# A change to a kernel

A Trainium2 kernel in raw Bass. Each change is traced through the code before it is run; then its result is given, and at the end why.

## The inputs

From the reference program:

~~~python
kernel_name = 'mk_conv_seq_d2_conv_nchw128_r4_f4dc82'
~~~

The reference program's inputs, by name, type and shape:

~~~text
x: float32 [32, 32, 16, 16]
L0_conv_ln1_w: float32 [32]
L0_conv_ln2_w: float32 [32]
L0_conv_dw_w: float32 [16, 1, 3, 3]
L0_conv_dw_b: float32 [16]
L0_conv_qkvl_w: float32 [32, 16, 1, 1]
L0_conv_qkvl_b: float32 [32]
L0_conv_fc1_w: float32 [128, 32, 1, 1]
L0_conv_fc1_b: float32 [128]
L0_conv_pos_w: float32 [128, 1, 3, 3]
L0_conv_pos_b: float32 [128]
L0_conv_fc2_w: float32 [32, 128, 1, 1]
L0_conv_fc2_b: float32 [32]
L1_conv_Wq: float32 [32, 32]
L1_conv_bq: float32 [32]
L1_conv_Wk: float32 [32, 32]
L1_conv_bk: float32 [32]
L1_conv_Wv: float32 [32, 32]
L1_conv_bv: float32 [32]
~~~

## The kernel

This version passes the check below. Parts that the changes do not touch are left out, as marked.

~~~python
from contextlib import ExitStack
import concourse.bass as bass
from concourse import mybir
ALU = mybir.AluOpType
ACT = mybir.ActivationFunctionType
F32 = mybir.dt.float32
AX_X = mybir.AxisListType.X
P = 128
C = 32
G = P // C
B = 32
SIDE = 16
NPIX = SIDE * SIDE
HALVES = 2
SLOTS = B // G
CHUNKS = SLOTS // 2
BANK = 512
C2, C4 = C // 2, C // 4
HID = 128
ROW = SIDE + 1
ROWS = SIDE + 2
IMAGE = ROWS * ROW
INNER = ROW + 1
CLASSES = 4
POOLED = NPIX // 4
QK = 2 * G * C4
LN_EPS = 1e-5
PROBS = 4
TAPS = [(dy, dx) for dy in (-1, 0, 1) for dx in (-1, 0, 1)]
CENTRE = 4
TAP_ORDER = [4, 0, 1, 2, 3, 5, 6, 7, 8]
LOW = (0, 1, 2, 3)
HIGH = (4, 5, 6, 7)
ON_DVE = 0
ON_PE = (1, 2, 3)
PIXEL_ORDER = (1, 2, 0, 3)
UNIT_ROWS = 2 * SIDE + 2
UNIT_STEPS = 2 * 9
def columns(sizes):
    at, out = 0, {}
    for name, n in sizes:
        out[name] = (at, at + n)
        at += n
    return out, at
FIRST_COLS, FIRST_N = columns([("centre", C), ("mean", C), ("ln1_w", 1), ("ln2_w", 1)])
SECOND_COLS, SECOND_N = columns([
# ... lines 47 to 49 left out
THIRD_COLS, THIRD_N = columns([
# ... lines 51 to 53 left out
def quadrant(q):
    return slice(C * q, C * (q + 1))
def rotated(g, t):
    return (g + t) % G
def build(nc, x_in, first_in, second_in, third_in, out):
    with ExitStack() as ctx:
        def sb(name, shape):
            return ctx.enter_context(nc.sbuf_tensor(name, shape, F32))
        def sem(name):
            return ctx.enter_context(nc.semaphore(name))
        ps = ctx.enter_context(nc.psum_tensor("ps", [P, 8, BANK], F32))
# ... lines 65 to 87 left out
        X = sb("X", [P, CHUNKS, BANK])
        v_tok = sb("v_tok", [P, SLOTS, 2 * P])
# ... lines 90 to 93 left out
        def c1(name):
            return first[:, FIRST_COLS[name][0]:FIRST_COLS[name][1]]
        def c2(name):
            return second[:, SECOND_COLS[name][0]:SECOND_COLS[name][1]]
        def c3(name):
            return third[:, THIRD_COLS[name][0]:THIRD_COLS[name][1]]
        def slot(buf, s):
            return buf[:, s // 2, (s % 2) * NPIX:(s % 2 + 1) * NPIX]
        def slots(ap):
            return ap.rearrange("p (t n) -> p t n", n=NPIX)
        def in_rows(ap):
            return ap.rearrange("p (y s) -> p y s", s=SIDE)
        def padded(buf, first, n, tap):
            dy, dx = TAPS[tap]
            off = first * IMAGE + INNER + dy * ROW + dx
            return buf[:, off:off + n * IMAGE].rearrange("p (i y s) -> p i y s", i=n, s=ROW)[:, :, 0:SIDE, 0:SIDE]
        def inside(images, tap):
            dy, dx = TAPS[tap]
            return images[:, :, max(0, -dy):SIDE - max(0, dy), max(0, -dx):SIDE - max(0, dx)]
        def pixels(ap):
            return ap.rearrange("p (i y s) -> p i y s", y=SIDE, s=SIDE)
        def h_first(k, g):
            return (G * k + g) * 2
        def two(banks):
            lo, hi = banks
            return ps[:, lo:hi + 1:hi - lo, :]
        def pair(banks, k):
            return two(banks[2 * (k % 2):2 * (k % 2) + 2])[:, :, 0:NPIX]
        def acc_buf(k, g):
            return acc[:, G * (ON_PE.index(k) % 2) + g, :]
        def unit_buf(lo, hi):
            return unit[:, lo:hi, :].rearrange("p u (t n) -> p u t n", t=2)[:, :, :, 0:NPIX]
        def turn_of(k):
            return PIXEL_ORDER.index(k)
        def slot_turn(s):
            return 2 * turn_of(s // 2) + s % 2
# ... lines 130 to 144 left out
        fc1_done, hid_gelu, conv_done, conv_gelu, unit_step, unit_gelu, fc2_done, X_ready = (
            sem("fc1_done"), sem("hid_gelu"), sem("conv_done"), sem("conv_gelu"), sem("unit_step"), sem("unit_gelu"), sem("fc2_done"), sem("X_ready"))
        qk_of_pair, qk_of_slot, q_ready, k_ready, v_proj, v_ready = (
            sem("qk_of_pair"), sem("qk_of_slot"), sem("q_ready"), sem("k_ready"), sem("v_proj"), sem("v_ready"))
        scores_done, max_ready, exp_done, v_scaled, av_done, y_ready, stored = (
            sem("scores_done"), sem("max_ready"), sem("exp_done"), sem("v_scaled"), sem("av_done"),
            sem("y_ready"), sem("stored"))
        dve_chain, sums_inverted, last_v_scaled = sem("dve_chain"), sem("sums_inverted"), sem("last_v_scaled")
        block = ctx.enter_context(nc.Block())
        @block.sync
        def _(sp):
            def load(k):
                sp.dma_start(x[:, k, :], x_in[:, k * BANK:(k + 1) * BANK]).then_inc(x_loaded[k], 16)
            load(0)
            load(1)
            sp.dma_start(second[:, :], second_in).then_inc(second_loaded, 16)
            load(2)
            load(3)
            sp.dma_start(third[:, :], third_in).then_inc(third_loaded, 16)
            for k in PIXEL_ORDER[:-1]:
                sp.wait_ge(y_ready, 2 * turn_of(k) + 2)
                sp.dma_start(out[:, k * BANK:(k + 1) * BANK], m[:, k, :]).then_inc(stored, 16)
            for s in range(SLOTS - 2, SLOTS):
                sp.wait_ge(y_ready, s + 1)
                sp.dma_start(out[:, s * NPIX:(s + 1) * NPIX], slot(m, s)).then_inc(stored, 16)
            sp.wait_ge(stored, 16 * (CHUNKS + 1))
        @block.gpsimd
        def _(pool):
            pool.memset(eps_col[:, :], LN_EPS).then_inc(eps_set, 1)
            images = hpad[:, h_first(ON_DVE, 0) * IMAGE:(h_first(ON_DVE, G) + 1) * IMAGE]
            rows = images[:, 0:2 * G * IMAGE].rearrange("p (i y s) -> p i y s", i=2 * G, s=ROW)
            below = images[:, IMAGE - ROW:IMAGE - ROW + 2 * G * IMAGE].rearrange("p (i c) -> p i c", i=2 * G)
            pool.memset(images[:, 0:ROW], 0.0).then_inc(unit_border_zeroed, 1)
            pool.memset(below[:, :, 0:2 * ROW], 0.0).then_inc(unit_border_zeroed, 1)
            pool.memset(rows[:, :, 1:SIDE + 1, 0:1], 0.0).then_inc(unit_border_zeroed, 1)
            pool.memset(kf[:, :, :], 0.0).then_inc(kf_zeroed, 1)
            pool.memset(att_blocks[:, :, :], 0.0).then_inc(blocks_zeroed, 1)
            pool.wait_ge(second_loaded, 16)
            pool.tensor_copy(mix_w[:, :, :], c2("keep").unsqueeze(1).to_broadcast([P, SLOTS, C])
                             ).then_inc(mix_preset, 1)
            def scale_values(s):
                pool.wait_ge(sums_inverted, slot_turn(s) + 1)
                v = v_tok[:, s, :].rearrange("p (n c) -> p n c", c=C)
                pool.tensor_tensor(v, v, row_inv[:, s, :].unsqueeze(2).to_broadcast([P, 2 * G, C]), ALU.mult
                                   ).then_inc(v_scaled, 1)
            for k in PIXEL_ORDER:
                scale_values(2 * k)
                if k != PIXEL_ORDER[-1]:
                    scale_values(2 * k + 1)
        @block.tensor
        def _(pe):
            def centre(ln, k, banks):
                for t in range(2):
                    s = 2 * k + t
                    for g in range(G):
                        last = pe.matmul(ps[quadrant(rotated(g, s)), banks[s % 4], 0:NPIX], c1("centre")[quadrant(g), :],
                                         slot((x, res1)[ln], s)[quadrant(g), :], start=True, stop=True)
                last.then_inc(centred[ln], 1)
            def variance(ln, k, banks):
                pe.wait_ge(squared[ln], k + 1)
                for t in range(2):
                    s = 2 * k + t
                    for g in range(G):
                        q = rotated(g, s)
                        last = pe.matmul(ps[quadrant(g), banks[s % 4], 0:NPIX], c1("mean")[quadrant(q), :],
                                         slot(swapped, s)[quadrant(q), :], start=True, stop=True)
                last.then_inc(var_ready[ln], 1)
            def qk(H, bank):
                for a in range(2):
                    k = 2 * H + a
                    pe.wait_ge(parity_split, CLASSES * (k + 1))
                    for cl in range(CLASSES):
                        at = (a * CLASSES + cl) * QK
                        last = pe.matmul(ps[:, bank, at:at + QK], parity[:, k, cl * P:(cl + 1) * P],
                                         c2("qk_w"), start=True, stop=True)
                last.then_inc(qk_proj, 1)
            def attn_conv_taps(H, lo, hi, banks):
                for i in range(lo, hi):
                    tap = TAP_ORDER[i]
                    for t in range(G):
                        s = G * H + t
                        for g in range(G):
                            last = pe.matmul(inside(pixels(ps[quadrant(rotated(g, s)), banks[t], 0:NPIX]), tap),
                                             c2("attn_taps")[quadrant(g), tap * C:(tap + 1) * C],
                                             inside(padded(npad[quadrant(g), :], s, 1, tap), tap),
                                             start=i == 0, stop=i == 8)
                if hi == 9:
                    last.then_inc(attn_conv, 1)
            def pool_queries(H, bank):
                pe.wait_ge(qk_gelu, H + 1)
                q_cols = qk_tok[:, H, :].rearrange("p (a k w d) -> p a k w d", a=2, k=CLASSES, w=2)
                for cl in range(CLASSES):
                    last = pe.matmul(ps[:, bank, 0:QK], c2("pool")[:, cl * P:(cl + 1) * P],
                                     q_cols[:, :, cl, 0, :], start=cl == 0, stop=cl == CLASSES - 1)
                last.then_inc(q_pooled, 1)
            def channel_scores(H, banks):
                pe.wait_ge(k_pooled, H + 1)
                pe.wait_ge(q_scaled, H + 1)
                for half in range(2):
                    rows = slice(POOLED * half, POOLED * (half + 1))
                    for a in range(2):
                        for g in range(G):
                            q = rotated(g, 2 * a + half)
                            last = pe.matmul(ps[quadrant(q), banks[half], a * C4:(a + 1) * C4],
                                             kf[rows, 2 * H + a, quadrant(g)],
                                             qf[rows, 2 * H + a, g * C4:(g + 1) * C4], start=True, stop=True)
                last.then_inc(att_scores, 1)
            def turn(H, bank):
                pe.wait_ge(att_placed, H + 1)
                for t in range(G):
                    for q in range(G):
                        last = pe.matmul(ps[quadrant(q), bank, t * C4:(t + 1) * C4],
                                         att_blocks[quadrant(q), H, t * C:(t + 1) * C],
                                         c2("ident")[quadrant(q), :], start=True, stop=True)
                last.then_inc(att_turned, 1)
            def mix(H, banks):
                pe.wait_ge(mix_ready, H + 1)
                pe.wait_ge(attn_gelu, 2 * H + 2)
                for t in range(G):
                    s = G * H + t
                    for g in range(G):
                        q = rotated(g, s)
                        last = pe.matmul(ps[quadrant(g), banks[t], 0:NPIX], mix_w[quadrant(q), s, :],
                                         slot(swapped, s)[quadrant(q), :],
                                         start=True, stop=True)
                last.then_inc(mixed, 1)
            def fc1(k, g, bank):
                pe.matmul(ps[:, bank, :], c3("fc1_w")[quadrant(g), :], m[quadrant(g), k, :],
                          start=True, stop=True).then_inc(fc1_done, 1)
            def fc1_all(k, banks):
                pe.wait_ge(normed[1], k + 1)
                for g in range(G):
                    fc1(k, g, banks[g])
            def conv_taps(k, lo, hi, banks, groups=range(G)):
                for i in range(lo, hi):
                    tap = TAP_ORDER[i]
                    for g in groups:
                        for r in range(G):
                            last = pe.matmul(inside(pixels(ps[quadrant(rotated(r, g)), banks[g], :]), tap),
                                             c3("taps")[quadrant(r), tap * C:(tap + 1) * C],
                                             inside(padded(hpad[quadrant(r), :], h_first(k, g), 2, tap), tap),
                                             start=i == 0, stop=i == 8)
                if hi == 9:
                    last.then_inc(conv_done, 1)
            def fc2_hidden(k, bank):
                for g in range(G):
                    pe.matmul(ps[quadrant(g), bank, :], c3("fc2_w"), padded(hpad, h_first(k, g), 2, CENTRE),
                              start=True, stop=False)
            def fc2_hidden_slots(k, banks):
                for t in range(2):
                    for g in range(G):
                        pe.matmul(ps[quadrant(g), banks[t], 0:NPIX], c3("fc2_w"),
                                  padded(hpad, h_first(k, g) + t, 1, CENTRE), start=True, stop=False)
            def fc2_conv_slots(k, banks):
                pe.wait_ge(conv_gelu, G * (ON_PE.index(k) + 1))
                for t in range(2):
                    for g in range(G):
                        last = pe.matmul(ps[quadrant(g), banks[t], 0:NPIX], c3("fc2_rot")[:, g * C:(g + 1) * C],
                                         acc_buf(k, g)[:, t * NPIX:(t + 1) * NPIX], start=False, stop=True)
                    last.then_inc(fc2_done, 1)
            def fc2_conv(k, bank):
                for g in range(G):
                    pe.wait_ge(conv_gelu, G * ON_PE.index(k) + g + 1)
                    last = pe.matmul(ps[quadrant(g), bank, :], c3("fc2_rot")[:, g * C:(g + 1) * C], acc_buf(k, g),
                                     start=False, stop=True)
                last.then_inc(fc2_done, 1)
            def fc2_units(k, bank):
                for g in range(G):
                    pe.wait_ge(unit_gelu, g // 2 + 1)
                    last = pe.matmul(ps[quadrant(g), bank, :], c3("fc2_w"), unit_buf(g, g + 1)[:, 0, :, :],
                                     start=False, stop=True)
                last.then_inc(fc2_done, 1)
            def project(w, s, bank, half=0):
                for g in range(G):
                    last = pe.matmul(ps[quadrant(rotated(g, s)), bank, half * NPIX:(half + 1) * NPIX],
                                     c3(w)[quadrant(g), :], slot(X, s)[quadrant(g), :],
                                     start=True, stop=True)
                return last
            def queries_and_keys(k, banks):
                pe.wait_ge(X_ready, turn_of(k) + 1)
                for half, w in enumerate(("wk", "wq")):
                    for t in range(2):
                        last = project(w, 2 * k + t, banks[t], half)
                last.then_inc(qk_of_pair, 1)
            def query_and_key(s, bank):
                pe.wait_ge(X_ready, 3 if s < 2 else s - 2)
                project("wk", s, bank, 0)
                project("wq", s, bank, 1).then_inc(qk_of_slot, 1)
            def values(k, bank):
                pe.wait_ge(X_ready, turn_of(k) + 1)
                for t in range(2):
                    for jt in range(2):
                        at = (2 * t + jt) * P
                        last = pe.matmul(ps[:, bank, at:at + P], X[:, k, at:at + P], c3("wv"), start=True, stop=True)
                last.then_inc(v_proj, 1)
            def scores(s, quadrants, banks):
                for jt in range(2):
                    for q in quadrants:
                        last = pe.matmul(ps[:, banks[q], jt * NPIX:(jt + 1) * NPIX],
                                         slot(swapped, s)[quadrant(q), jt * P:(jt + 1) * P],
                                         slot(rstd, s)[quadrant(q), :], start=True, stop=True)
                last.then_inc(scores_done, 1)
            def weighted_values(s, bank):
                if s < SLOTS - 1:
                    pe.wait_ge(v_scaled, slot_turn(s) + 1)
                for jt in range(2):
                    if s == SLOTS - 1:
                        pe.wait_ge(last_v_scaled, jt + 1)
                    for g in range(G):
                        at = jt * P + g * C
                        last = pe.matmul(ps[quadrant(g), bank, 0:NPIX], v_tok[:, s, at:at + C],
                                         prob[:, G * (slot_turn(s) % PROBS) + g, jt * NPIX:(jt + 1) * NPIX],
                                         start=jt == 0, stop=jt == 1)
                last.then_inc(av_done, 1)
            pe.wait_ge(first_loaded, 16)
            pe.wait_ge(x_loaded[0], 16)
            centre(0, 0, LOW)
            pe.wait_ge(x_loaded[1], 16)
            centre(0, 1, LOW)
            variance(0, 0, LOW)
            variance(0, 1, LOW)
            pe.wait_ge(x_loaded[2], 16)
            centre(0, 2, HIGH)
            pe.wait_ge(x_loaded[3], 16)
            centre(0, 3, HIGH)
            variance(0, 2, HIGH)
            variance(0, 3, HIGH)
            pe.wait_ge(second_loaded, 16)
            pe.wait_ge(normed[0], 4)
            attn_conv_taps(0, 0, 1, LOW)
            pe.wait_ge(log_ready[0], 3)
            qk(0, 4)
            attn_conv_taps(0, 1, 4, LOW)
            pool_queries(0, 5)
            attn_conv_taps(0, 4, 6, LOW)
            pe.wait_ge(kf_zeroed, 1)
            pe.wait_ge(log_ready[0], 4)
            channel_scores(0, (6, 7))
            attn_conv_taps(0, 6, 9, LOW)
            qk(1, 4)
            turn(0, 5)
            pe.wait_ge(attn_gelu, 2)
            mix(0, LOW)
            pool_queries(1, 6)
            pe.wait_ge(res1_ready, 1)
            centre(1, 0, LOW)
            pe.wait_ge(res1_ready, 2)
            centre(1, 1, LOW)
            channel_scores(1, (5, 7))
            variance(1, 0, LOW)
            variance(1, 1, LOW)
            pe.wait_ge(att_shifted, 2)
            attn_conv_taps(1, 0, 3, HIGH)
            pe.wait_ge(log_ready[1], 1)
            turn(1, 0)
            attn_conv_taps(1, 3, 5, HIGH)
            pe.wait_ge(third_loaded, 16)
            pe.wait_ge(log_ready[1], 2)
            pe.wait_ge(mix_ready, 2)
            fc1_all(0, LOW)
            attn_conv_taps(1, 5, 7, HIGH)
            pe.wait_ge(normed[1], 2)
            pe.wait_ge(hid_gelu, 1)
            fc1(1, 0, 0)
            fc1(1, 1, 1)
            attn_conv_taps(1, 7, 8, HIGH)
            pe.wait_ge(hid_gelu, 2)
            fc1(1, 2, 2)
            fc1(1, 3, 3)
            attn_conv_taps(1, 8, 9, HIGH)
            pe.wait_ge(hid_gelu, 4)
            conv_taps(1, 0, 1, LOW)
            pe.wait_ge(attn_gelu, 4)
            mix(1, HIGH)
            conv_taps(1, 1, 3, LOW)
            pe.wait_ge(res1_ready, 3)
            centre(1, 2, HIGH)
            pe.wait_ge(res1_ready, 4)
            centre(1, 3, HIGH)
            conv_taps(1, 3, 4, LOW)
            variance(1, 2, HIGH)
            variance(1, 3, HIGH)
            conv_taps(1, 4, 7, LOW)
            pe.wait_ge(log_ready[1], 4)
            pe.wait_ge(normed[1], 3)
            for g in range(G):
                fc1(2, g, HIGH[g])
            conv_taps(1, 7, 9, LOW)
            pe.wait_ge(hid_gelu, 6)
            conv_taps(2, 0, 1, HIGH)
            pe.wait_ge(normed[1], 4)
            pe.wait_ge(conv_gelu, 2)
            fc1(3, 0, 0)
            fc1(3, 1, 1)
            pe.wait_ge(conv_gelu, 4)
            fc1(3, 2, 2)
            fc1(3, 3, 3)
            pe.wait_ge(hid_gelu, 7)
            fc2_hidden(1, 0)
            fc2_conv(1, 0)
            conv_taps(2, 1, 2, HIGH)
            pe.wait_ge(hid_gelu, 8)
            queries_and_keys(1, (1, 2))
            conv_taps(2, 2, 3, HIGH)
            pe.wait_ge(q_ready, 2)
            pe.wait_ge(k_ready, 2)
            scores(2, range(G), LOW)
            conv_taps(2, 3, 6, HIGH)
            pe.wait_ge(exp_done, 2)
            scores(3, (0, 1), LOW)
            conv_taps(2, 6, 7, HIGH)
            pe.wait_ge(exp_done, 4)
            scores(3, (2, 3), LOW)
            conv_taps(2, 7, 8, HIGH)
            pe.wait_ge(exp_done, 5)
            values(1, 0)
            conv_taps(2, 8, 9, HIGH)
            pe.wait_ge(exp_done, 8)
            conv_taps(3, 0, 1, LOW, (1, 2, 3))
            pe.wait_ge(v_ready, 1)
            conv_taps(3, 0, 1, LOW, (0,))
            conv_taps(3, 1, 2, LOW)
            pe.wait_ge(conv_gelu, 5)
            fc2_hidden(2, 4)
            pe.wait_ge(conv_gelu, 6)
            weighted_values(2, 5)
            fc2_conv(2, 4)
            weighted_values(3, 6)
            pe.wait_ge(y_ready, 1)
            queries_and_keys(2, (7, 5))
            conv_taps(3, 2, 3, LOW)
            pe.wait_ge(q_ready, 4)
            pe.wait_ge(k_ready, 4)
            pe.wait_ge(y_ready, 2)
            scores(4, range(G), HIGH)
            conv_taps(3, 3, 6, LOW)
            pe.wait_ge(exp_done, 10)
            scores(5, (0, 1), HIGH)
            conv_taps(3, 6, 7, LOW)
            pe.wait_ge(exp_done, 12)
            scores(5, (2, 3), HIGH)
            conv_taps(3, 7, 8, LOW)
            pe.wait_ge(exp_done, 13)
            fc2_hidden(0, 4)
            fc2_units(0, 4)
            conv_taps(3, 8, 9, LOW)
            pe.wait_ge(exp_done, 14)
            values(2, 5)
            pe.wait_ge(exp_done, 15)
            query_and_key(0, 6)
            pe.wait_ge(conv_gelu, 9)
            values(0, 0)
            pe.wait_ge(exp_done, 16)
            pe.wait_ge(q_ready, 5)
            pe.wait_ge(k_ready, 5)
            scores(0, range(G), HIGH)
            pe.wait_ge(conv_gelu, 10)
            query_and_key(1, 1)
            pe.wait_ge(v_ready, 3)
            weighted_values(4, 0)
            pe.wait_ge(conv_gelu, 12)
            fc2_hidden_slots(3, (2, 3))
            fc2_conv_slots(3, (2, 3))
            pe.wait_ge(q_ready, 6)
            pe.wait_ge(k_ready, 6)
            pe.wait_ge(exp_done, 18)
            scores(1, (0, 1), HIGH)
            query_and_key(6, 2)
            query_and_key(7, 3)
            weighted_values(5, 1)
            pe.wait_ge(exp_done, 20)
            scores(1, (2, 3), HIGH)
            pe.wait_ge(y_ready, 4)
            pe.wait_ge(q_ready, 8)
            pe.wait_ge(k_ready, 8)
            scores(6, range(G), LOW)
            pe.wait_ge(exp_done, 24)
            scores(7, range(G), HIGH)
            pe.wait_ge(exp_done, 25)
            values(3, 0)
            pe.wait_ge(exp_done, 26)
            weighted_values(0, 1)
            pe.wait_ge(exp_done, 27)
            weighted_values(1, 2)
            pe.wait_ge(exp_done, 7 * G)
            weighted_values(6, 3)
            pe.wait_ge(exp_done, 8 * G - 2)
            weighted_values(7, 0)
        @block.scalar
        def _(act):
            def square(ln, k, banks):
                act.wait_ge(centred[ln], k + 1)
                act.activation(slots(swapped[:, k, :]), pair(banks, k), ACT.Square
                               ).then_inc(squared[ln], 1)
            def inverse_root(ln, k, banks):
                act.wait_ge(var_ready[ln], k + 1)
                act.activation(slots(rstd[:, k, :]), pair(banks, k), ACT.Ln, bias=eps_col[:, :]
                               ).then_inc(log_ready[ln], 1)
                act.wait_ge(log_ready[ln], k + 1)
                act.activation(rstd[:, k, :], rstd[:, k, :], ACT.Exp, scale=-0.5).then_inc(rstd_ready[ln], 1)
            def qk_act(H, bank):
                act.wait_ge(qk_proj, H + 1)
                act.activation(qk_tok[:, H, :], ps[:, bank, :], ACT.Gelu).then_inc(qk_gelu, 1)
            def scale_queries(H, bank):
                act.wait_ge(q_pooled, H + 1)
                act.activation(qf[:, 2 * H:2 * H + 2, :], ps[:, bank, 0:QK].rearrange("p (a d) -> p a d", a=2),
                               ACT.Copy, scale=1.0 / 9.0).then_inc(q_scaled, 1)
            def channel_exp(H):
                act.wait_ge(att_shifted, H + 1)
                act.activation(att[:, H, :], att[:, H, :], ACT.Exp).then_inc(att_exp, 1)
            def attn_act(k, banks):
                act.wait_ge(attn_conv, k // 2 + 1)
                act.activation(slots(swapped[:, k, :]), pair(banks, k), ACT.Gelu,
                               bias=c2("attn_b")).then_inc(attn_gelu, 1)
            def hidden(k, g, banks):
                act.wait_ge(fc1_done, G * k + g + 2)
                act.activation(padded(hpad, h_first(k, g), 4, CENTRE),
                               two(banks).rearrange("p g (t y s) -> p (g t) y s", t=2, s=SIDE),
                               ACT.Gelu, bias=c3("fc1_b")).then_inc(hid_gelu, 1)
            def conv_act(k, banks):
                act.wait_ge(conv_done, ON_PE.index(k) + 1)
                if ON_PE.index(k) >= 2:
                    act.wait_ge(fc2_done, ON_PE.index(k) - 1)
                for g in range(G):
                    act.activation(acc_buf(k, g), ps[:, banks[g], :], ACT.Gelu, bias=c3("pos_b")[:, g:g + 1]
                                   ).then_inc(conv_gelu, 1)
            def unit_act(g):
                act.wait_ge(unit_step, UNIT_STEPS * (g // 2 + 1))
                both = unit_buf(g, g + 2)
                act.activation(both, both, ACT.Gelu).then_inc(unit_gelu, 1)
            def keys(k, banks):
                act.wait_ge(qk_of_pair, turn_of(k) + 1)
                act.activation(slot(swapped, 2 * k), ps[:, banks[0], 0:NPIX], ACT.Identity, bias=c3("bk")
                               ).then_inc(k_ready, 1)
                act.wait_ge(q_ready, 2 * turn_of(k) + 1)
                act.activation(slot(swapped, 2 * k + 1), ps[:, banks[1], 0:NPIX], ACT.Identity, bias=c3("bk")
                               ).then_inc(k_ready, 1)
            def key_slot(s, bank):
                act.wait_ge(qk_of_slot, s - 3)
                act.activation(slot(swapped, s), ps[:, bank, 0:NPIX], ACT.Identity, bias=c3("bk")).then_inc(k_ready, 1)
            def pixel_exp_by_tokens(s, banks):
                act.wait_ge(av_done, slot_turn(s) - PROBS + 1)
                for jt in range(2):
                    for q in range(G):
                        g = (q - s) % G
                        act.wait_ge(max_ready, G * slot_turn(s) + q + 1)
                        last = act.activation(prob[:, G * (slot_turn(s) % PROBS) + g, jt * NPIX:(jt + 1) * NPIX],
                                              ps[:, banks[q], jt * NPIX:(jt + 1) * NPIX], ACT.Exp,
                                              bias=smax[:, s, 2 * q + jt:2 * q + jt + 1],
                                              accum_out=row_sum[:, s, jt * G + g:jt * G + g + 1])
                    last.then_inc(exp_done, 2)
            def pixel_exp(s, banks, quadrants=range(G)):
                if slot_turn(s) >= PROBS:
                    act.wait_ge(av_done, slot_turn(s) - PROBS + 1)
                for n, q in enumerate(quadrants):
                    g = (q - s) % G
                    act.wait_ge(max_ready, G * slot_turn(s) + n + 1)
                    for jt in range(2):
                        last = act.activation(prob[:, G * (slot_turn(s) % PROBS) + g, jt * NPIX:(jt + 1) * NPIX],
                                              ps[:, banks[q], jt * NPIX:(jt + 1) * NPIX], ACT.Exp,
                                              bias=smax[:, s, 2 * q + jt:2 * q + jt + 1],
                                              accum_out=row_sum[:, s, jt * G + g:jt * G + g + 1])
                    last.then_inc(exp_done, 1)
            exp_tables, gelu_tables = "natural_log_exp_and_others", "gelu_and_others"
            act.dma_start(first[:, :], first_in).then_inc(first_loaded, 16)
            act.preload_act_table_set(exp_tables)
            act.wait_ge(eps_set, 1)
            square(0, 0, LOW)
            square(0, 1, LOW)
            inverse_root(0, 0, LOW)
            inverse_root(0, 1, LOW)
            square(0, 2, HIGH)
            square(0, 3, HIGH)
            inverse_root(0, 2, HIGH)
            inverse_root(0, 3, HIGH)
            act.preload_act_table_set(gelu_tables)
            qk_act(0, 4)
            act.preload_act_table_set(exp_tables)
            scale_queries(0, 5)
            channel_exp(0)
            act.preload_act_table_set(gelu_tables)
            act.wait_ge(second_loaded, 16)
            attn_act(0, LOW)
            attn_act(1, LOW)
            qk_act(1, 4)
            act.preload_act_table_set(exp_tables)
            scale_queries(1, 6)
            square(1, 0, LOW)
            square(1, 1, LOW)
            channel_exp(1)
            inverse_root(1, 0, LOW)
            inverse_root(1, 1, LOW)
            act.preload_act_table_set(gelu_tables)
            act.wait_ge(third_loaded, 16)
            hidden(0, 0, (0, 1))
            hidden(0, 2, (2, 3))
            hidden(1, 0, (0, 1))
            hidden(1, 2, (2, 3))
            attn_act(2, HIGH)
            attn_act(3, HIGH)
            act.preload_act_table_set(exp_tables)
            square(1, 2, HIGH)
            square(1, 3, HIGH)
            inverse_root(1, 2, HIGH)
            inverse_root(1, 3, HIGH)
            act.preload_act_table_set(gelu_tables)
            hidden(2, 0, (4, 5))
            hidden(2, 2, (6, 7))
            conv_act(1, LOW)
            hidden(3, 0, (0, 1))
            hidden(3, 2, (2, 3))
            act.preload_act_table_set(exp_tables)
            keys(1, (1, 2))
            pixel_exp(2, LOW)
            pixel_exp(3, LOW)
            act.preload_act_table_set(gelu_tables)
            conv_act(2, HIGH)
            unit_act(0)
            unit_act(2)
            act.preload_act_table_set(exp_tables)
            keys(2, (7, 5))
            pixel_exp(4, HIGH)
            pixel_exp(5, HIGH)
            act.preload_act_table_set(gelu_tables)
            conv_act(3, LOW)
            act.preload_act_table_set(exp_tables)
            pixel_exp(0, HIGH)
            key_slot(6, 2)
            key_slot(7, 3)
            pixel_exp(1, HIGH)
            pixel_exp(6, LOW)
            pixel_exp_by_tokens(7, HIGH)
        @block.vector
        def _(dve):
            count = [0]
            def link(ins):
                count[0] += 1
                ins.then_inc(dve_chain, 1)
                dve.wait_ge(dve_chain, count[0])
            def normalise_input(k):
                dve.wait_ge(rstd_ready[0], k + 1)
                for s in (2 * k, 2 * k + 1):
                    dve.scalar_tensor_tensor(out=padded(npad, s, 1, CENTRE)[:, 0, :, :], in0=in_rows(slot(x, s)),
                                             scalar=c1("ln1_w"), in1=in_rows(slot(rstd, s)),
                                             op0=ALU.mult, op1=ALU.mult).then_inc(normed[0], 1)
            def split_parities(k):
                dve.wait_ge(normed[0], 2 * (k + 1))
                for cl in range(CLASSES):
                    dve.tensor_scalar(parity[:, k, cl * P:(cl + 1) * P].rearrange("p (t i j) -> p t i j", t=2, j=SIDE // 2),
                                      padded(npad, 2 * k, 2, CENTRE)[:, :, cl // 2::2, cl % 2::2],
                                      c2("qk_keep"), c2("qk_one"), ALU.mult, ALU.add).then_inc(parity_split, 1)
            def pool_keys(H):
                dve.wait_ge(qk_gelu, H + 1)
                k_cols = qk_tok[:, H, :].rearrange("p (a k w g d) -> p a w g d k", a=2, k=CLASSES, w=2, g=G)
                for a in range(2):
                    ins = dve.tensor_reduce(
                        kf[:, 2 * H + a, :].rearrange("p (g c) -> p g c", g=G)[:, :, 0:C4],
                        k_cols[:, a, 1, :, :, :], AX_X, ALU.max)
                ins.then_inc(k_pooled, 1)
            def softmax_in(H, banks):
                dve.wait_ge(att_scores, H + 1)
                lo, hi = banks
                raw = ps[:, lo:hi + 1:hi - lo, 0:2 * C4].rearrange("p h (a d) -> p a h d", a=2)
                peak = att_max[:, H, :].rearrange("p (a h) -> p a h", a=2)
                link(dve.tensor_reduce(peak, raw, AX_X, ALU.max))
                dve.tensor_tensor(att[:, H, :].rearrange("p (a h d) -> p a h d", a=2, h=2), raw,
                                  peak.unsqueeze(3).to_broadcast([P, 2, 2, C4]), ALU.subtract
                                  ).then_inc(att_shifted, 1)
            def softmax_out(H):
                dve.wait_ge(att_exp, H + 1)
                e = att[:, H, :].rearrange("p (t d) -> p t d", t=G)
                link(dve.tensor_reduce(att_sum[:, H, :], e, AX_X, ALU.add))
                link(dve.reciprocal(att_inv[:, H, :], att_sum[:, H, :]))
                dve.tensor_tensor(att_blocks[:, H, :].rearrange("p (t c) -> p t c", t=G)[:, :, 0:C4], e,
                                  att_inv[:, H, :].unsqueeze(2).to_broadcast([P, G, C4]), ALU.mult
                                  ).then_inc(att_placed, 1)
            def mix_weights(H, bank):
                dve.wait_ge(att_turned, H + 1)
                dve.tensor_copy(mix_w[:, G * H:G * (H + 1), C - C4:C], ps[:, bank, 0:G * C4].rearrange("p (t d) -> p t d", t=G)
                                ).then_inc(mix_ready, 1)
            def residual(k, banks):
                dve.wait_ge(mixed, k // 2 + 1)
                dve.tensor_tensor(slots(res1[:, k, :]), pair(banks, k), slots(x[:, k, :]), ALU.add
                                  ).then_inc(res1_ready, 1)
            def normalise(k):
                dve.wait_ge(rstd_ready[1], k + 1)
                dve.scalar_tensor_tensor(out=m[:, k, :], in0=res1[:, k, :], scalar=c1("ln2_w"),
                                         in1=rstd[:, k, :], op0=ALU.mult, op1=ALU.mult).then_inc(normed[1], 1)
            def conv_steps(lo, hi):
                for n in range(lo, hi):
                    both, within = divmod(n, UNIT_STEPS)
                    i, g = within // 2, 2 * both + within % 2
                    if within == 0:
                        dve.wait_ge(hid_gelu, G // 2 * ON_DVE + both + 1)
                    tap = TAP_ORDER[i]
                    dy, dx = TAPS[tap]
                    weight = c3("unit_taps")[:, tap:tap + 1]
                    at = h_first(ON_DVE, g) * IMAGE + INNER + dy * ROW + dx
                    source = hpad[:, at:at + UNIT_ROWS * ROW].rearrange("p (y s) -> p y s", s=ROW)[:, :, 0:SIDE]
                    sums = unit[:, g, 0:UNIT_ROWS * SIDE].rearrange("p (y s) -> p y s", s=SIDE)
                    if i == 0:
                        dve.tensor_scalar(sums, source, weight, c3("pos_b")[:, 0:1], ALU.mult, ALU.add
                                          ).then_inc(unit_step, 1)
                    else:
                        dve.wait_ge(unit_step, n - 1)
                        dve.scalar_tensor_tensor(out=sums, in0=source, scalar=weight, in1=sums,
                                                 op0=ALU.mult, op1=ALU.add).then_inc(unit_step, 1)
            def finish_block(k, bank):
                dve.wait_ge(fc2_done, turn_of(k) + 1)
                dve.scalar_tensor_tensor(out=X[:, k, :], in0=ps[:, bank, :], scalar=c3("fc2_b"), in1=res1[:, k, :],
                                         op0=ALU.add, op1=ALU.add).then_inc(X_ready, 1)
            def queries(k, banks):
                dve.wait_ge(qk_of_pair, turn_of(k) + 1)
                dve.tensor_scalar(slot(rstd, 2 * k + 1), ps[:, banks[1], NPIX:BANK], c3("bq"), None, ALU.add
                                  ).then_inc(q_ready, 1)
                dve.wait_ge(k_ready, 2 * turn_of(k) + 1)
                dve.tensor_scalar(slot(rstd, 2 * k), ps[:, banks[0], NPIX:BANK], c3("bq"), None, ALU.add
                                  ).then_inc(q_ready, 1)
            def finish_block_slot(s, bank):
                dve.wait_ge(fc2_done, s - 2)
                dve.scalar_tensor_tensor(out=slot(X, s), in0=ps[:, bank, 0:NPIX], scalar=c3("fc2_b"), in1=slot(res1, s),
                                         op0=ALU.add, op1=ALU.add).then_inc(X_ready, 1)
            def key_and_query(s, bank):
                dve.wait_ge(qk_of_slot, s + 1)
                dve.tensor_scalar(slot(swapped, s), ps[:, bank, 0:NPIX], c3("bk"), None, ALU.add).then_inc(k_ready, 1)
                dve.tensor_scalar(slot(rstd, s), ps[:, bank, NPIX:BANK], c3("bq"), None, ALU.add).then_inc(q_ready, 1)
            def query_slot(s, bank):
                dve.wait_ge(k_ready, slot_turn(s) + 1)
                dve.tensor_scalar(slot(rstd, s), ps[:, bank, NPIX:BANK], c3("bq"), None, ALU.add).then_inc(q_ready, 1)
            def scale_values_by_tokens(s, jt):
                dve.wait_ge(exp_done, G * slot_turn(s) + 2 * (jt + 1))
                link(dve.reciprocal(row_inv[:, s, jt * G:(jt + 1) * G], row_sum[:, s, jt * G:(jt + 1) * G]))
                v = v_tok[:, s, jt * P:(jt + 1) * P].rearrange("p (n c) -> p n c", c=C)
                dve.tensor_tensor(v, v, row_inv[:, s, jt * G:(jt + 1) * G].unsqueeze(2).to_broadcast([P, G, C]), ALU.mult
                                  ).then_inc(last_v_scaled, 1)
            def values(k, bank):
                dve.wait_ge(v_proj, turn_of(k) + 1)
                dve.tensor_tensor(v_tok[:, 2 * k:2 * k + 2, :].rearrange("p t (j c) -> p (t j) c", j=2),
                                  ps[:, bank, :].rearrange("p (n c) -> p n c", c=P),
                                  c3("bv").unsqueeze(1).to_broadcast([P, 4, P]), ALU.add).then_inc(v_ready, 1)
            def maxima(s, quadrants, banks, scored):
                dve.wait_ge(scores_done, scored)
                for q in quadrants:
                    dve.tensor_reduce(smax[:, s, 2 * q:2 * q + 2], ps[:, banks[q], :].rearrange("p (j i) -> p j i", j=2),
                                      AX_X, ALU.max, negate=True).then_inc(max_ready, 1)
            def maxima_of_two(s, q, banks, scored):
                dve.wait_ge(scores_done, scored)
                dve.tensor_reduce(smax[:, s, 2 * q:2 * q + 4], two(banks[q:q + 2]).rearrange("p b (j i) -> p (b j) i", j=2),
                                  AX_X, ALU.max, negate=True).then_inc(max_ready, 2)
            def invert_sums(s):
                dve.wait_ge(exp_done, G * (slot_turn(s) + 1))
                dve.reciprocal(row_inv[:, s, :], row_sum[:, s, :]).then_inc(sums_inverted, 1)
            def finish(s, bank):
                dve.wait_ge(av_done, slot_turn(s) + 1)
                dve.tensor_tensor(slot(m, s), ps[:, bank, 0:NPIX], slot(X, s), ALU.add).then_inc(y_ready, 1)
            dve.wait_ge(first_loaded, 16)
            for k in range(CHUNKS):
                dve.wait_ge(x_loaded[k], 16)
                normalise_input(k)
                if k == 0:
                    dve.wait_ge(second_loaded, 16)
                split_parities(k)
            dve.wait_ge(kf_zeroed, 1)
            pool_keys(0)
            softmax_in(0, (6, 7))
            dve.wait_ge(blocks_zeroed, 1)
            softmax_out(0)
            dve.wait_ge(mix_preset, 1)
            mix_weights(0, 5)
            pool_keys(1)
            residual(0, LOW)
            residual(1, LOW)
            softmax_in(1, (5, 7))
            softmax_out(1)
            mix_weights(1, 0)
            normalise(0)
            normalise(1)
            dve.wait_ge(third_loaded, 16)
            dve.wait_ge(unit_border_zeroed, 3)
            conv_steps(0, 8)
            residual(2, HIGH)
            residual(3, HIGH)
            conv_steps(8, 13)
            normalise(2)
            conv_steps(13, 14)
            normalise(3)
            conv_steps(14, 26)
            finish_block(1, 0)
            conv_steps(26, 27)
            queries(1, (1, 2))
            conv_steps(27, 28)
            maxima(2, range(G), LOW, 1)
            conv_steps(28, 30)
            maxima(3, (0, 1), LOW, 2)
            conv_steps(30, 31)
            maxima(3, (2, 3), LOW, 3)
            conv_steps(31, 32)
            values(1, 0)
            invert_sums(2)
            conv_steps(32, 34)
            invert_sums(3)
            conv_steps(34, 36)
            finish(2, 5)
            finish_block(2, 4)
            finish(3, 6)
            queries(2, (7, 5))
            maxima(4, range(G), HIGH, 4)
            maxima(5, (0, 1), HIGH, 5)
            maxima(5, (2, 3), HIGH, 6)
            finish_block(0, 4)
            values(2, 5)
            invert_sums(4)
            invert_sums(5)
            key_and_query(0, 6)
            values(0, 0)
            maxima(0, (0, 1), HIGH, 7)
            key_and_query(1, 1)
            maxima(0, (2, 3), HIGH, 7)
            finish_block_slot(6, 2)
            finish_block_slot(7, 3)
            maxima(1, (0, 1), HIGH, 8)
            finish(4, 0)
            query_slot(6, 2)
            query_slot(7, 3)
            finish(5, 1)
            maxima(1, (2, 3), HIGH, 9)
            maxima_of_two(6, 0, LOW, 10)
            maxima_of_two(6, 2, LOW, 10)
            invert_sums(0)
            maxima_of_two(7, 0, HIGH, 11)
            values(3, 0)
            maxima_of_two(7, 2, HIGH, 11)
            invert_sums(1)
            invert_sums(6)
            finish(0, 1)
            finish(1, 2)
            scale_values_by_tokens(7, 0)
            scale_values_by_tokens(7, 1)
            finish(6, 3)
            finish(7, 0)
def kernel(x, L0_conv_ln1_w, L0_conv_ln2_w, L0_conv_dw_w, L0_conv_dw_b, L0_conv_qkvl_w, L0_conv_qkvl_b,
           L0_conv_fc1_w, L0_conv_fc1_b, L0_conv_pos_w, L0_conv_pos_b, L0_conv_fc2_w, L0_conv_fc2_b,
           L1_conv_Wq, L1_conv_bq, L1_conv_Wk, L1_conv_bk, L1_conv_Wv, L1_conv_bv):
    import numpy as np
    import concourse.bacc as bacc
    from concourse.bass_utils import run_bass_kernel_spmd
    f = np.float32
    def arr(a):
        return np.asarray(a)
    def stacked(a):
        return np.tile(arr(a).reshape(C, -1), (G, 1))
    def diagonals(taps):
        n = len(taps)
        out = np.zeros((n, 9, C), f)
        out[np.arange(n), :, np.arange(n) % C] = taps
        return out
    def turned(a):
        a = arr(a).reshape(G, C, -1)
        return np.stack([np.concatenate([a[(q - g) % G] for q in range(G)]) for g in range(G)], 1)
    side2 = SIDE // 2
    pool = np.zeros((P, CLASSES, P), f)
    for cl in range(CLASSES):
        for half in range(2):
            for i in range(side2):
                for j in range(side2):
                    for a in ((i,) if cl // 2 == 0 else (i - 1, i)):
                        for b in ((j,) if cl % 2 == 0 else (j - 1, j)):
                            if a >= 0 and b >= 0:
                                pool[half * POOLED + a * side2 + b, cl, half * POOLED + i * side2 + j] = 1
    qk_keep = np.ones((P, 1), f)
    qk_keep[0] = 0
    qk_one = np.zeros((P, 1), f)
    qk_one[0] = 1
    dw = arr(L0_conv_dw_w).reshape(C2, 9)
    wall = arr(L0_conv_qkvl_w).reshape(4, C4, C2)
    ball = arr(L0_conv_qkvl_b).reshape(4, C4)
    attn_taps = np.zeros((C, 9, C), f)
    attn_taps[np.arange(C2), :, C2 + np.arange(C2)] = dw
    attn_taps[C2:, CENTRE, 0:C4] = wall[2].T
    attn_taps[C2:, CENTRE, C4:C2] = wall[3].T
    attn_b = np.concatenate([ball[2], ball[3], arr(L0_conv_dw_b)])
    keep = np.zeros((C, C), f)
    keep[C2 + np.arange(C2), np.arange(C2)] = 1
    keep[C4 + np.arange(C4), C2 + np.arange(C4)] = 1
    ident = np.zeros((C, C4), f)
    ident[np.arange(C4), np.arange(C4)] = 1
    qk_w = np.zeros((P, 2, G, C4), f)
    for g in range(G):
        for which in range(2):
            qk_w[C * g + C2:C * (g + 1), which, g] = wall[which].T
            qk_w[0, which, g] = ball[which]
    wv = np.zeros((P, P), f)
    for g in range(G):
        wv[C * g:C * (g + 1), C * g:C * (g + 1)] = arr(L1_conv_Wv).T
    fc2_w = arr(L0_conv_fc2_w).reshape(C, HID).T
    def side_by_side(cols, n, **parts):
        out = np.zeros((P, n), f)
        for name, (a, b) in cols.items():
            out[:, a:b] = parts[name].reshape(P, b - a)
        return out
    first = side_by_side(FIRST_COLS, FIRST_N, centre=stacked(np.eye(C, dtype=f) - f(1) / f(C)),
                         mean=stacked(np.full((C, C), f(1) / f(C))),
                         ln1_w=stacked(L0_conv_ln1_w), ln2_w=stacked(L0_conv_ln2_w))
    second = side_by_side(SECOND_COLS, SECOND_N, qk_w=qk_w, qk_keep=qk_keep, qk_one=qk_one,
                          attn_taps=stacked(attn_taps), attn_b=stacked(attn_b), pool=pool, ident=stacked(ident),
                          keep=stacked(keep))
    third = side_by_side(THIRD_COLS, THIRD_N, fc1_w=stacked(arr(L0_conv_fc1_w).reshape(HID, C).T),
                         fc1_b=arr(L0_conv_fc1_b), taps=diagonals(arr(L0_conv_pos_w).reshape(HID, 9)), unit_taps=arr(L0_conv_pos_w).reshape(HID, 9),
                         pos_b=turned(L0_conv_pos_b), fc2_w=fc2_w, fc2_rot=turned(fc2_w),
                         fc2_b=stacked(L0_conv_fc2_b), wq=stacked(arr(L1_conv_Wq).T), wk=stacked(arr(L1_conv_Wk).T),
                         wv=wv, bq=stacked(L1_conv_bq), bk=stacked(L1_conv_bk),
                         bv=np.broadcast_to(np.tile(arr(L1_conv_bv), G), (P, P)))
    xs = arr(x).reshape(G, SLOTS, C, NPIX).transpose(0, 2, 1, 3).reshape(P, CHUNKS * BANK)
    nc = bacc.Bacc("TRN2", target_bir_lowering=False, num_devices=1)
    arrays = {"x_in": np.ascontiguousarray(xs), "first_in": first, "second_in": second, "third_in": third}
    args = [nc.dram_tensor(n, a.shape, F32, kind="ExternalInput").ap() for n, a in arrays.items()]
    args.append(nc.dram_tensor("y", (P, CHUNKS * BANK), F32, kind="ExternalOutput").ap())
    build(nc, *args)
    r = run_bass_kernel_spmd(nc, [arrays], core_ids=[0])
    y = np.asarray(r.results[0]["y"]).reshape(G, C, SLOTS, NPIX)
    return y.transpose(0, 2, 1, 3).reshape(B, C, SIDE, SIDE)
~~~

## The check

Each version is built for the chip and then run in the instruction-level simulator with its race detector on. The run must end, and the outputs must be finite and agree with the reference within bounds. A version can fail by a data race, a semaphore race, a deadlock, NaN or inf, wrong values, a read of memory that it has not written, or a refusal by the build. The simulator fills memory that was never written with NaN and refuses most reads of bytes that still belong to an earlier tile.

## Change 1, to the kernel above

~~~diff
--- before.py
+++ after.py
@@ -488,20 +488,16 @@
             fc2_hidden(0, 4)
             fc2_units(0, 4)
             conv_taps(3, 8, 9, LOW)
-            pe.wait_ge(exp_done, 14)
-            values(2, 5)
             pe.wait_ge(exp_done, 15)
             query_and_key(0, 6)
             pe.wait_ge(conv_gelu, 9)
-            values(0, 0)
+            values(2, 0)
             pe.wait_ge(exp_done, 16)
             pe.wait_ge(q_ready, 5)
             pe.wait_ge(k_ready, 5)
             scores(0, range(G), HIGH)
             pe.wait_ge(conv_gelu, 10)
             query_and_key(1, 1)
-            pe.wait_ge(v_ready, 3)
-            weighted_values(4, 0)
             pe.wait_ge(conv_gelu, 12)
             fc2_hidden_slots(3, (2, 3))
             fc2_conv_slots(3, (2, 3))
@@ -511,25 +507,30 @@
             scores(1, (0, 1), HIGH)
             query_and_key(6, 2)
             query_and_key(7, 3)
-            weighted_values(5, 1)
+            weighted_values(4, 0)
             pe.wait_ge(exp_done, 20)
             scores(1, (2, 3), HIGH)
-            pe.wait_ge(y_ready, 4)
+            weighted_values(5, 1)
             pe.wait_ge(q_ready, 8)
             pe.wait_ge(k_ready, 8)
-            scores(6, range(G), LOW)
+            scores(6, (2, 3), LOW)
+            pe.wait_ge(y_ready, 4)
+            scores(6, (0, 1), LOW)
             pe.wait_ge(exp_done, 24)
             scores(7, range(G), HIGH)
             pe.wait_ge(exp_done, 25)
-            values(3, 0)
+            values(0, 2)
             pe.wait_ge(exp_done, 26)
-            weighted_values(0, 1)
+            values(3, 3)
             pe.wait_ge(exp_done, 27)
-            weighted_values(1, 2)
-            pe.wait_ge(exp_done, 7 * G)
-            weighted_values(6, 3)
+            weighted_values(0, 0)
+            pe.wait_ge(exp_done, 28)
+            weighted_values(1, 1)
+            pe.wait_ge(v_ready, 3)
+            weighted_values(6, 2)
+            pe.wait_ge(v_ready, 4)
             pe.wait_ge(exp_done, 8 * G - 2)
-            weighted_values(7, 0)
+            weighted_values(7, 3)
         @block.scalar
         def _(act):
             def square(ln, k, banks):
@@ -672,7 +673,7 @@
             key_slot(6, 2)
             key_slot(7, 3)
             pixel_exp(1, HIGH)
-            pixel_exp(6, LOW)
+            pixel_exp(6, LOW, (2, 3, 0, 1))
             pixel_exp_by_tokens(7, HIGH)
         @block.vector
         def _(dve):
@@ -852,36 +853,36 @@
             maxima(5, (0, 1), HIGH, 5)
             maxima(5, (2, 3), HIGH, 6)
             finish_block(0, 4)
-            values(2, 5)
+            key_and_query(0, 6)
+            values(2, 0)
             invert_sums(4)
             invert_sums(5)
-            key_and_query(0, 6)
-            values(0, 0)
             maxima(0, (0, 1), HIGH, 7)
+            maxima_of_two(0, 2, HIGH, 7)
             key_and_query(1, 1)
-            maxima(0, (2, 3), HIGH, 7)
             finish_block_slot(6, 2)
             finish_block_slot(7, 3)
             maxima(1, (0, 1), HIGH, 8)
-            finish(4, 0)
             query_slot(6, 2)
             query_slot(7, 3)
+            finish(4, 0)
+            maxima_of_two(1, 2, HIGH, 9)
             finish(5, 1)
-            maxima(1, (2, 3), HIGH, 9)
-            maxima_of_two(6, 0, LOW, 10)
             maxima_of_two(6, 2, LOW, 10)
+            maxima_of_two(6, 0, LOW, 11)
             invert_sums(0)
-            maxima_of_two(7, 0, HIGH, 11)
-            values(3, 0)
-            maxima_of_two(7, 2, HIGH, 11)
+            maxima_of_two(7, 0, HIGH, 12)
+            values(0, 2)
+            maxima_of_two(7, 2, HIGH, 12)
+            values(3, 3)
             invert_sums(1)
             invert_sums(6)
-            finish(0, 1)
-            finish(1, 2)
+            finish(0, 0)
+            finish(1, 1)
             scale_values_by_tokens(7, 0)
             scale_values_by_tokens(7, 1)
-            finish(6, 3)
-            finish(7, 0)
+            finish(6, 2)
+            finish(7, 3)
 def kernel(x, L0_conv_ln1_w, L0_conv_ln2_w, L0_conv_dw_w, L0_conv_dw_b, L0_conv_qkvl_w, L0_conv_qkvl_b,
            L0_conv_fc1_w, L0_conv_fc1_b, L0_conv_pos_w, L0_conv_pos_b, L0_conv_fc2_w, L0_conv_fc2_b,
            L1_conv_Wq, L1_conv_bq, L1_conv_Wk, L1_conv_bk, L1_conv_Wv, L1_conv_bv):
~~~

### Trace

1. The diff, hunk by hunk.
- PE, first hunk: `values(2, 5)` and its `exp_done` 14 wait go. `values(0, 0)` becomes `values(2, 0)` (bank 0). `weighted_values(4, 0)` leaves this place together with its `v_ready` 3 wait.
- PE, second hunk: `weighted_values(4, 0)` and `(5, 1)` move later. `scores(6, …)` splits into banks 2,3 and then 0,1. `values(0, 2)` and `values(3, 3)` come late. Weighted values for 0, 1, 6, 7 use banks 0, 1, 2, 3, with new `v_ready` 3 and 4 waits.
- ACT: `pixel_exp(6, LOW, (2, 3, 0, 1))`.
- DVE: `key_and_query(0, 6)`, `values`, maxima, `finish` and score counts are reordered. `values(0, 2)` now stands after `invert_sums(0)`.

2. Counts. `PIXEL_ORDER = (1, 2, 0, 3)` gives `slot_turn` 2→0, 3→1, 4→2, 5→3, 0→4, 1→5, 6→6, 7→7. `scores_done` now runs: slot 0 gives 7, slot 1 gives 8 and 9, slot 6 gives 10 (quadrants 2,3) and 11 (0,1), slot 7 gives 12. The DVE arguments 7, 7, 8, 9, 10 for `(6, 2)`, 11 for `(6, 0)`, 12, 12 agree.

3. Does `max_ready` still name the right quadrant for slot 6? `pixel_exp` waits for `G * slot_turn(s) + n + 1`, so 25, 26, 27, 28 for q = 2, 3, 0, 1. DVE runs `maxima_of_two(6, 2, …)` first, raising the count from 24 to 26, then `maxima_of_two(6, 0, …)` raises it to 28. The order matches. For slot 0 the counts are 17, 18, then 20; for slot 1 they are 21, 22, then 24. All are reached in order.

4. Bank 0: may `values(2, 0)` write it? `conv_gelu` 9 marks the first `conv_act(3)` read of bank 0 complete. DVE reads the bank in `values(2, 0)`. `weighted_values(4, 0)` then waits for `v_scaled` 3, from the pool after `sums_inverted` 3, and `invert_sums(4)` stands after that DVE read. The Trainium skill calls the VectorE queue strict FIFO, and the removed `v_ready` wait is covered along this chain. `scores(6, (0, 1), LOW)` waits for `y_ready` 4, thus after `finish(4, 0)` and `finish(5, 1)`.

5. Bank 5 no longer holds value projections; `scores(0, …)` reuses it after `exp_done` 16, when slot 5's exponentials are read. Bank 6 is protected by `q_ready` 5 and `k_ready` 5, and bank 4 by `X_ready` 3 inside `query_and_key(0, 6)`. Bank 1: `query_and_key(1, 1)` is read before `q_ready` 6 and `k_ready` 6, which PE awaits ahead of `weighted_values(5, 1)`.

6. Banks 2 and 3: `scores(6, (2, 3), LOW)` needs `q_ready` 8 and `k_ready` 8, after `query_slot` and `key_slot` have read them. `values(0, 2)` after `exp_done` 25 follows the exp of bank 2; `values(3, 3)` after 26 follows bank 3. `weighted_values(0, 0)` after 27 and `(1, 1)` after 28 follow banks 0 and 1. `weighted_values(6, 2)` awaits `v_ready` 3, which in order 1, 2, 0, 3 is the DVE read of bank 2. `(7, 3)` awaits `v_ready` 4.

7. Is there a cycle? `weighted_values(4, 0)` needs `sums_inverted` 3, needing `exp_done` 12, already met. `pixel_exp(6)` needs `av_done` 3 and `pixel_exp_by_tokens(7)` needs 4, both issued before `scores(7)`. DVE's `finish(4, 0)` precedes `maxima_of_two(1, 2, HIGH, 9)`, and PE issues `weighted_values(4, 0)` before that scoring. `values(0, 2)` on DVE stands between the slot 7 maxima and needs `exp_done` 25 from ACT, which needs `max_ready` 25 and `av_done` 3. No loop forms.

8. Now who orders the pool's use of `v_tok`? `scale_values(s)` has one wait, `pool.wait_ge(sums_inverted, slot_turn(s) + 1)`, and then multiplies `v_tok[:, s, :]` in place. For slot 0 the count is 5. The increments come in the order 2, 3, 4, 5, 0, 1, 6, so `invert_sums(0)` is the fifth.
 The slot 0 and 1 tokens are written by DVE `values(k=0)`, which writes `v_tok[:, 0:2, :]`. Before the change, `values(0, 0)` stood ahead of `invert_sums(0)`. Now the DVE order is `invert_sums(0)`, `maxima_of_two(7, 0, HIGH, 12)`, `values(0, 2)`. The fifth increment therefore releases the pool before the write is even issued.

9. Can something else hold the pool back? Its scalings before that are those of slots 2, 3, 4, 5 only, released by counts 1 to 4. `v_ready` is awaited only by PE. Nothing on the pool waits for `v_ready` 3 or `v_proj` 3. No printed line orders the pool's read and write of `v_tok[:, 0, :]` against the DVE write.

10. What values arise? DVE's write needs `v_proj` 3, which PE gives only after `exp_done` 25 and after `scores(7)`; the pool needs `sums_inverted` 5 only. The pool will very likely go first, on slot 0 bytes that no printed line has written, giving NaN there. DVE later overwrites them with unscaled values. `weighted_values(0, 0)` waits for `v_scaled` 5 and not for `v_ready` 3, so its PE read is not ordered with the DVE write either; that is a second unordered pair.

11. The other late one: `values(3, 3)` stands before `invert_sums(1)` and `invert_sums(6)`, so slot 6 (count 7) is ordered. Slot 1 (count 6) comes after `values(0, 2)`, so it is ordered too. Slot 7 is scaled on DVE after its write. The fault is confined to slot 0.

12. Weighing. The bank moves, counts and new quadrant order close. Slot 0's `v_tok` does not: the DVE write of `values(0, 2)` and the pool's in-place multiply are unordered on every schedule. A NaN on the way is the rival symptom, if the pool's early read of unwritten bytes is checked before the race is reported; unnormalised attention for slot 0 would be the last consequence. The forecast is a data race on `v_tok`.

Verdict before the run: it fails with a data race (chance of passing: 4 in 100).

### Result

The version read memory that it had not written, or went out of bounds.

~~~text
RuntimeError: Attempt to read data for sbuf tensor v_tok (id: 30) accessed memory that's uninitialized
~~~

## Trying a fix

Steps 8 to 10 found it: the uninitialized `v_tok` read is the pool's slot 0 multiply, released by `sums_inverted` 5. The repair must place the DVE write `values(0, 2)` before `invert_sums(0)`; reordering these calls also covers the PE read through `v_scaled` 5.

~~~diff
--- before.py
+++ after.py
@@ -871,7 +871,7 @@
             maxima_of_two(6, 2, LOW, 10)
             maxima_of_two(6, 0, LOW, 11)
-            invert_sums(0)
             maxima_of_two(7, 0, HIGH, 12)
             values(0, 2)
+            invert_sums(0)
             maxima_of_two(7, 2, HIGH, 12)
             values(3, 3)
~~~

The fifth `sums_inverted` now follows the write of `v_tok[:, 0:2, :]`, as the sixth and seventh already follow their writes. The order of slots 0, 1, 6 is kept, so no count changes. The risk is a cycle: `values(0, 2)` needs `v_proj` 3, which PE gives after `exp_done` 25 and before its wait for `v_scaled` 5, so none forms. A bank fault hidden by the early stop is possible but not seen. Chance of passing: 93 in 100.

The patched version passed the check.

The run confirms the order on `v_tok` and shows no second fault; it was not run on a chip. The patch cures the fault and keeps the new banks. It gives up starting slot 0's reciprocal before `maxima_of_two(7, 0, HIGH, 12)` and `values(0, 2)`. The cause says "must place the DVE write", which is false: a pool wait for `v_ready` 3 before slot 0's scaling would also supply the order.

## Why change 1 failed

The deciding rule comes from the code: a semaphore covers only what precedes its increment. The kernel before the change ran `values(0, 0)` ahead of `invert_sums(0)`, so the one count that the pool awaits covered the tokens as well, in the VectorE queue that the Trainium skill's PSUM page calls strict FIFO.

A chip could be harmed (not run): nothing orders the two, so the pool could scale stale bytes, and DVE could then store unscaled values.

The trace in hindsight. Steps 8 to 10 reached the cause; step 12 ranked the symptom wrongly. It closed with "The forecast is a data race on `v_tok`", assuming the race report would precede the check on unwritten memory.

The printed check lists such a read as its own failure. The pool's read comes alone: the DVE write still has to pass `scores_done` 12, a maximum and `v_proj` 3. A refused read at that point leaves no second access to pair with. Step 10 also called the result NaN, but the checker refuses the read itself.

The second pair of step 10, PE's `weighted_values(0, 0)` against the DVE write, is real in the failing version. The patched version lacks it: the DVE write now leads through `sums_inverted` 5 and the pool to `v_scaled` 5.

To carry over. When a producer is moved past the increment that releases an in-place consumer on another engine, check whether the consumer has any other wait for it. If the producer is the first writer and waits much longer than the consumer, expect the unwritten read before a race report.
